# A change to a kernel

A Trainium2 kernel in raw Bass. Each change is traced through the code before it is run; then its result is given, and at the end why.

## The kernel

This version passes the check below. Lines that stand in the diff are not repeated here, as marked.

~~~python
from contextlib import ExitStack
import numpy as np
import concourse.bass as bass
from concourse import mybir
F32 = mybir.dt.float32
F32R = mybir.dt.float32r
I32 = mybir.dt.int32
ALU = mybir.AluOpType
ACT = mybir.ActivationFunctionType
AX_X = mybir.AxisListType.X
P = 128
D = 128
SEQ = 256
BLK = 512
TILES = BLK // P
SEQS = BLK // SEQ
EXPERTS = 8
CHUNKS = 32
TOPK = 2
GAMMA = 0.984375
EPS = 1e-5
LAG = 6
# ... lines 23 to 35 stand in the diff
    gap = chunk[None, :] - chunk[:, None]
    diag = np.where(gap > 0, GAMMA ** (2.0 * np.maximum(gap, 0)), 0.0)
    off = GAMMA ** (2.0 * (gap + P // 2))
    between = np.concatenate([diag, off, diag], axis=1)
    norm = [np.sqrt(sum(GAMMA ** k for k in range(i + 1))) for i in range(3)]
    within = np.zeros((P, P))
    for s in range(P):
        for c in range(2):
            t = 2 * (s // 2) + c
# ... lines 45 to 53 stand in the diff
        ctx.enter_context(nc.allow_non_contiguous_dma(reason="token ids and gate weights: 4-byte elements"))
        def sb(name, shape, dt=F32):
            return ctx.enter_context(nc.sbuf_tensor(name, shape, dt))
        def sem(name):
            return ctx.enter_context(nc.semaphore(name))
        w1_raw = sb("w1_raw", [P, CHUNKS, P])
        w1_hi = sb("w1_hi", [P, CHUNKS, P], F32R)
        w1_lo = sb("w1_lo", [P, CHUNKS, P], F32R)
        w2_sb = sb("w2_sb", [P, CHUNKS, D])
        wa = sb("wa", [P, 3 * D + EXPERTS])
# ... lines 64 to 90 stand in the diff
        att_abs = sb("att_abs", [P, TILES])
        att_den = sb("att_den", [P, TILES])
        att_rden = sb("att_rden", [P, TILES])
        h_mid = sb("h_mid", [P, 2, TILES, D])
        xT = sb("xT", [P, BLK])
        x_hi = sb("x_hi", [P, 2, BLK], F32R)
        x_lo = sb("x_lo", [P, 2, BLK], F32R)
        top = sb("top", [P, TILES, 8])
        top_rel = sb("top_rel", [P, TILES, TOPK])
        top_exp = sb("top_exp", [P, TILES, TOPK])
        top_sum = sb("top_sum", [P, TILES])
        top_rsum = sb("top_rsum", [P, TILES])
        gate = sb("gate", [P, TOPK, TILES])
        gate_all = sb("gate_all", [P, 2, TOPK, BLK])
        zs = sb("zs", [P, ZBUFS, TOPK, BLK])
        g = sb("g", [P, ZBUFS, TOPK, BLK])
        s = sb("s", [P, SBUFS, BLK])
        yT = sb("yT", [P, BLK])
        o = sb("o", [P, TILES, D])
        z = [ctx.enter_context(nc.psum_tensor(f"z{i}", [P, BLK], F32)) for i in range(ZBUFS)]
# ... lines 111 to 126 stand in the diff
        xT_psum, xT_ok, x_hi_ok, x_lo_ok = sem("xT_psum"), sem("xT_ok"), sem("x_hi_ok"), sem("x_lo_ok")
        logits, top_ok, top_rel_ok, top_exp_ok, top_sum_ok, top_rsum_ok, gate_ok = (
            sem(n) for n in ("logits", "top_ok", "top_rel_ok", "top_exp_ok", "top_sum_ok", "top_rsum_ok", "gate_ok"))
        gate_out, gate_in = sem("gate_out"), sem("gate_in")
        z_ok, zs_ok, g_ok, s_ok = sem("z_ok"), sem("zs_ok"), sem("g_ok"), sem("s_ok")
        mixed, yT_ok, y_psum, o_ok, stored = (sem(n) for n in ("mixed", "yT_ok", "y_psum", "o_ok", "stored"))
        def run_blocks(body_of):
            eng, body = body_of
            body(0, 0)
            body(1, 1)
            with eng.Fori(1, blocks // 2 - 1) as j:
                body(j * 2, 0)
                body(j * 2 + 1, 1)
            body(blocks - 2, 0, rows_left=False)
# ... lines 141 to 146 stand in the diff
            def spread_gate(a, par):
                sp.wait_ge(gate_ok, a + 1)
                sp.dma_start(gate_d[par].rearrange("k (t p) -> p k t", p=P), gate[:]).then_inc(gate_out, 16)
                sp.wait_ge(gate_out, a * 16 + 16)
                if not first(a, 2):
                    sp.wait_ge(zs_ok, a * CHUNKS - CHUNKS)
                sp.dma_start(gate_all[:, par], gate_d[par:par + 1].broadcast_to([P, TOPK, BLK])).then_inc(gate_in, 16)
# ... lines 154 to 173 stand in the diff
            def body(b, par, rows_left=True, front_left=True):
                if not first(b):
                    store(b - 1)
                if front_left:
                    spread_gate(b + 1, 1 - par)
            run_blocks((sp, body))
            store(blocks - 1)
            sp.wait_ge(stored, 16 * blocks)
        @block.gpsimd
        def _(pool):
            def take_ids(a):
                if not first(a, 2):
                    pool.wait_ge(rows_gathered, a * (16 * TILES))
                pool.tensor_copy(ids_now[:], ids[:, bass.ds(a * TILES, TILES)]).then_inc(ids_now_ok, 1)
            def await_ids(a):
                pool.wait_ge(ids_now_ok, a + 1)
# ... lines 190 to 203 stand in the diff
            def add(b, c):
                pool.wait_ge(g_ok, b * CHUNKS + (c + 1))
                if not (first(b) and c < SBUFS):
                    pool.wait_ge(mixed, b * CHUNKS + (c - SBUFS + 1))
                pool.tensor_tensor(s[:, c % SBUFS, :], g[:, c % ZBUFS, 0, :], g[:, c % ZBUFS, 1, :],
                                   ALU.add).then_inc(s_ok, 1)
# ... lines 210 to 229 stand in the diff
                    if rows_left and c == POOL_AT["gather"][0]:
                        await_ids(b + 2)
# ... lines 232 to 261 stand in the diff
                    act.wait_ge(y_psum, b)
                act.activation(yT[:], acc[par][:], ACT.Identity, bias=b2_twice[:, 0:1]).then_inc(yT_ok, 1)
            def gelus(b, c):
                act.wait_ge(zs_ok, b * CHUNKS + (c + 1))
                if not (first(b) and c < ZBUFS):
                    act.wait_ge(s_ok, b * CHUNKS + (c - ZBUFS + 1))
# ... lines 268 to 289 stand in the diff
                    gelus(b, c)
                    if c == ACT_AT["yT"] and not first(b):
# ... lines 292 to 334 stand in the diff
                                             ALU.mult, ALU.add, att_sum[:, n:n + 1]).then_inc(att_in_ok, 1)
                dve.tensor_tensor(att[:, r, :], bank[:, 0:SCORE_W], between[:], ALU.mult).then_inc(att_between, 1)
            def att_norm(a):
                dve.wait_ge(att_in_ok, a * TILES + TILES)
                dve.scalar_tensor_tensor(out=att_abs[:], in0=att_sum[:], scalar=-1.0, in1=att_sum[:],
                                         op0=ALU.mult, op1=ALU.max).then_inc(att_abs_ok, 1)
                dve.wait_ge(att_abs_ok, a + 1)
                dve.tensor_scalar(att_den[:], att_abs[:], 1.0, None, ALU.max).then_inc(att_den_ok, 1)
                dve.wait_ge(att_den_ok, a + 1)
                dve.reciprocal(att_rden[:], att_den[:]).then_inc(att_rden_ok, 1)
                dve.wait_ge(att_rden_ok, a + 1)
                for n in range(TILES):
                    here = att[:, n // 2, diagonal(n)]
                    dve.wait_ge(att_between, a * SEQS + (n // 2 + 1))
                    dve.scalar_tensor_tensor(out=here, in0=att_in[:, n, :], scalar=att_rden[:, n:n + 1], in1=here,
                                             op0=ALU.mult, op1=ALU.add).then_inc(att_ok, 1)
            def residual(a, par):
# ... lines 352 to 364 stand in the diff
            def gates(a):
                dve.wait_ge(top_exp_ok, a + 1)
                dve.tensor_tensor(top_sum[:], top_exp[:, :, 0], top_exp[:, :, 1], ALU.add).then_inc(top_sum_ok, 1)
                dve.wait_ge(top_sum_ok, a + 1)
                dve.reciprocal(top_rsum[:], top_sum[:]).then_inc(top_rsum_ok, 1)
                dve.wait_ge(top_rsum_ok, a + 1)
                if not first(a):
                    dve.wait_ge(gate_out, a * 16)
                dve.tensor_tensor(gate[:], top_exp[:].rearrange("p t k -> p k t"),
                                  top_rsum[:].rearrange("p (o t) -> p o t", o=1).broadcast_to([P, TOPK, TILES]),
                                  ALU.mult).then_inc(gate_ok, 1)
            def finish(b, par):
# ... lines 377 to 383 stand in the diff
                    dve.wait_ge(gate_in, b * 16 + 16)
                dve.wait_ge(z_ok, b * CHUNKS + (c + 1))
                if not (first(b) and c < ZBUFS):
# ... lines 387 to 437 stand in the diff
                        att_seq(a, 1)
                    if front_left and c == DVE_AT["att2"]:
# ... lines 440 to 463 stand in the diff
        def _(te):
            def passes(psum, w_hi, w_lo, m_hi, m_lo):
# ... lines 466 to 527 stand in the diff
                if not (first(b) and c < ZBUFS):
                    te.wait_ge(zs_ok, b * CHUNKS + (c - ZBUFS + 1))
                passes(z[c % ZBUFS][:], w1_hi[:, c, :], w1_lo[:, c, :], x_hi[:, par], x_lo[:, par]).then_inc(z_ok, 1)
            def mix(b, par, c):
                te.wait_ge(s_ok, b * CHUNKS + (c + 1))
                if c == 0 and not first(b, 2):
# ... lines 534 to 556 stand in the diff
                a, nxt = b + 1, 1 - par
                for c in range(CHUNKS):
                    if c == 0:
                        te.wait_ge(x_lo_ok, b + 1)
                    hidden(b, par, c)
                    if c >= LAG:
                        mix(b, par, c - LAG)
                    elif not first(b):
                        mix(b - 1, nxt, CHUNKS + c - LAG)
                    if c == PE_AT["yT"] and not first(b):
                        if front_left:
# ... lines 568 to 591 stand in the diff
            y_turn(blocks - 1, o_ok, blocks - 1)
_INS = ["x", "L0_tok_pe", "L0_attn_W", "L0_attn_b", "L0_ffn_Wg", "L0_ffn_W1", "L0_ffn_b1", "L0_ffn_W2", "L0_ffn_b2"]
def kernel(**inputs):
    import concourse.bacc as bacc
    from concourse.bass_utils import run_bass_kernel_spmd
    nc = bacc.Bacc("TRN2", target_bir_lowering=False, num_devices=1)
    arrays = {f"in_{n}": np.ascontiguousarray(inputs[n]) for n in _INS}
    between, within = attention_factors()
    arrays.update(const_between=between, const_within=within, const_ident=np.eye(P, dtype=np.float32))
# ... lines 601 to 607 stand in the diff
~~~

## The check

Each version is built for the chip and then run in the instruction-level simulator with its race detector on. The run must end, and the outputs must be finite and agree with the reference within bounds. A version can fail by a data race, a semaphore race, a deadlock, NaN or inf, wrong values, a read of memory that it has not written, or a refusal by the build. The simulator fills memory that was never written with NaN and refuses most reads of bytes that still belong to an earlier tile.

## Change 1, to the kernel above

~~~diff
--- before.py
+++ after.py
@@ -23,13 +23,16 @@
 ZBUFS = 4
 SBUFS = 8
 SCORE_W = 3 * P
-POOL_AT = {"gather": (2, 4, 6, 8), "ids": 1, "rstd2": 10, "exp": 18, "rstd1": 19}
-DVE_AT = {"v": 1, "att0": 3, "att1": 4, "att2": 5, "out": 8, "h_mid": 9, "stats2": 10, "moments2": 11, "norm2": 14,
-          "x_lo": 17, "stats1": 18, "moments1": 19, "top": 20, "gate": 22, "norm1": 23}
-ACT_AT = {"yT": 4, "x_hi": 15, "xaT": 24, "q": 27, "k": 28}
-PE_AT = {"v": 1, "scores0": 3, "scores1": 4, "yT": 8, "attended": 10, "xT": 17, "logits": 20, "xaT": 26, "q": 28,
-         "k": 29}
-ROW_B1, ROW_BQKV, ROW_B2 = 0, CHUNKS, CHUNKS + 3
+POOL_AT = {"ids": 1, "gather": (2, 4, 6, 8), "rstd": 12, "exp": 20}
+DVE_AT = {"att0": 5, "att1": 6, "att2": 7, "out": 9, "h_mid": 11, "stats": 12, "moments": 13, "norm": 16,
+          "x_lo": 19, "top": 21, "gate": 24}
+ACT_AT = {"q": 0, "k": 1, "yT": 5, "x_hi": 17}
+PE_AT = {"q": 1, "k": 2, "scores0": 5, "scores1": 6, "yT": 9, "attended": 11, "xT": 19, "logits": 22}
+COLS_H, COLS_Q, COLS_K, COLS_V = (slice(n * D, (n + 1) * D) for n in range(4))
+TAB_W = 4 * D
+TAB_HALVES = (slice(0, 5), slice(5, 10))
+TAB_STORE = 2
+ROW_B1, ROW_B2 = 0, CHUNKS
 ROWS = ROW_B2 + EXPERTS
 def attention_factors():
     chunk = np.arange(P) // 2
@@ -45,9 +48,13 @@
             if t >= s:
                 within[s, t] = GAMMA ** (t - s) / norm[1 + s % 2] / np.sqrt(float(D))
     return between.astype(np.float32), within.astype(np.float32)
-def build(nc, tok, pe, w_qkv, b_qkv, w_gate, w1, b1, w2, b2, between_d, within_d, ident_d, out, gate_d):
+def build(nc, tok, pe, w_qkv, b_qkv, w_gate, w1, b1, w2, b2, between_d, within_d, ident_d, out, table_d, gate_d):
     blocks = tok.shape[0] * tok.shape[1] // BLK
     tok_v = tok.rearrange("b (t p) -> p (b t)", p=P)
+    ids_all = pe.shape[0]
+    tab_tiles = -(-ids_all // P)
+    tab_p = ids_all // tab_tiles
+    assert tab_p * tab_tiles == ids_all
     out_v = out.rearrange("b (t p) d -> p (b t) d", p=P)
     ctx = ExitStack()
     with ctx:
@@ -64,27 +71,32 @@
         between = sb("between", [P, SCORE_W])
         within = sb("within", [P, P])
         ident = sb("ident", [P, P])
-        rows = sb("rows", [ROWS, P])
+        small = sb("small", [ROWS, P])
         cols = sb("cols", [P, ROWS])
         b2_sum = sb("b2_sum", [P, 1])
         b2_twice = sb("b2_twice", [P, 1])
-        bv = sb("bv", [P, D])
-        minus_half = sb("minus_half", [P, TILES])
+        b_all = sb("b_all", [P, 3 * D])
+        minus_half = sb("minus_half", [P, tab_tiles])
         warm = sb("warm", [P, TILES])
-        eps = sb("eps", [P, TILES])
+        eps = sb("eps", [P, tab_tiles])
         euler = sb("euler", [P, TILES, TOPK])
+        tab = sb("tab", [tab_p, tab_tiles, TAB_W])
+        tab_stats = sb("tab_stats", [tab_p, tab_tiles, 6])
+        tab_mean_var = sb("tab_mean_var", [tab_p, tab_tiles, 2])
+        tab_var_eps = sb("tab_var_eps", [tab_p, tab_tiles])
+        tab_rstd = sb("tab_rstd", [tab_p, tab_tiles])
+        tab_xn = sb("tab_xn", [tab_p, tab_tiles, D])
+        tab_xnT = sb("tab_xnT", [P, tab_tiles, tab_p])
         ids = sb("ids", [P, blocks * TILES], I32)
         ids_now = sb("ids_now", [P, TILES], I32)
-        h_tok = sb("h_tok", [P, 2, TILES, D])
+        rows = sb("rows", [P, 2, TILES, TAB_W])
         stats = sb("stats", [P, TILES, 6])
         mean_var = sb("mean_var", [P, TILES, 2])
         var_eps = sb("var_eps", [P, TILES])
         rstd = sb("rstd", [P, TILES])
         xn = sb("xn", [P, TILES, D])
-        xaT = sb("xaT", [P, BLK])
         qT = sb("qT", [P, BLK])
         kT = sb("kT", [P, BLK])
-        v_sb = sb("v_sb", [P, TILES, D])
         att_in = sb("att_in", [P, TILES, P])
         att = sb("att", [P, SEQS, SCORE_W])
         att_sum = sb("att_sum", [P, TILES])
@@ -111,16 +123,20 @@
         acc = [ctx.enter_context(nc.psum_tensor(f"acc{i}", [P, BLK], F32)) for i in range(2)]
         even = ctx.enter_context(nc.psum_tensor("even", [P, BLK], F32))
         odd = ctx.enter_context(nc.psum_tensor("odd", [P, BLK], F32))
-        wa_in, w1_in, w2_in, const_in, rows_in = (sem(n) for n in ("wa_in", "w1_in", "w2_in", "const_in", "rows_in"))
+        wa_in, w1_in, w2_in, ident_in, const_in, small_in = (
+            sem(n) for n in ("wa_in", "w1_in", "w2_in", "ident_in", "const_in", "small_in"))
+        tab_stats_ok, tab_moments, tab_var_eps_ok, tab_rstd_ok, tab_normed, tab_xT_psum, tab_xT_ok = (
+            sem(n) for n in ("tab_stats_ok", "tab_moments", "tab_var_eps_ok", "tab_rstd_ok", "tab_normed", "tab_xT_psum", "tab_xT_ok"))
+        pe_in = [sem("pe_in_0"), sem("pe_in_1")]
+        tab_psum, tab_ok, tab_stored = sem("tab_psum"), sem("tab_ok"), sem("tab_stored")
         w1_hi_ok, w1_lo_ok = sem("w1_hi_ok"), sem("w1_lo_ok")
         warmed = sem("warmed")
         cols_psum, cols_ok, b2_ok, b2_twice_ok, pool_consts = (
             sem(n) for n in ("cols_psum", "cols_ok", "b2_ok", "b2_twice_ok", "pool_consts"))
         first_ids_in, ids_in, ids_now_ok, rows_gathered = sem("first_ids_in"), sem("ids_in"), sem("ids_now_ok"), sem("rows_gathered")
-        ln = [{n: sem(f"ln{w}_{n}") for n in ("stats", "moments", "var_eps", "rstd", "normed")} for w in (1, 2)]
-        xaT_psum, xaT_ok = sem("xaT_psum"), sem("xaT_ok")
-        q_psum, q_ok, k_psum, k_ok, v_psum, v_ok = (
-            sem(n) for n in ("q_psum", "q_ok", "k_psum", "k_ok", "v_psum", "v_ok"))
+        stats_ok, moments_ok, var_eps_ok, rstd_ok, normed = (
+            sem(n) for n in ("stats_ok", "moments_ok", "var_eps_ok", "rstd_ok", "normed"))
+        q_psum, q_ok, k_psum, k_ok = (sem(n) for n in ("q_psum", "q_ok", "k_psum", "k_ok"))
         scores, att_in_ok, att_abs_ok, att_den_ok, att_rden_ok, att_between, att_ok = (
             sem(n) for n in ("scores", "att_in_ok", "att_abs_ok", "att_den_ok", "att_rden_ok", "att_between", "att_ok"))
         attended, h_mid_ok = sem("attended"), sem("h_mid_ok")
@@ -141,6 +157,8 @@
             body(blocks - 1, 1, rows_left=False, front_left=False)
         def first(b, n=1):
             return isinstance(b, int) and b < n
+        def tab_bank(j):
+            return (acc[0], acc[1], odd, z[3])[j % 4]
         block = ctx.enter_context(nc.Block())
         @block.sync
         def _(sp):
@@ -154,20 +172,24 @@
             def store(b):
                 sp.wait_ge(o_ok, b + 1)
                 sp.dma_start(out_v[:, bass.ds(b * TILES, TILES), :], o[:]).then_inc(stored, 16)
-            sp.dma_start(ids[:, 0:TILES], tok_v[:, 0:TILES]).then_inc(first_ids_in, 16)
-            sp.dma_start(ident[:], ident_d).then_inc(const_in, 16)
+            pe_v, table_v = (x.rearrange("(p j) n -> p j n", j=tab_tiles) for x in (pe, table_d))
+            for half in TAB_HALVES:
+                sp.dma_start(tab[:, half, COLS_H], pe_v[:, half, :]).then_inc(pe_in[half.start > 0], 16)
+            sp.dma_start(ident[:], ident_d).then_inc(ident_in, 16)
             sp.dma_start(wa[:, 0:3 * D], w_qkv).then_inc(wa_in, 16)
             sp.dma_start(wa[:, 3 * D:], w_gate).then_inc(wa_in, 16)
-            sp.dma_start(rows[ROW_BQKV:ROW_B2, :], b_qkv.rearrange("(r d) -> r d", d=P)).then_inc(rows_in, 16)
-            sp.dma_start(rows[ROW_B1:ROW_BQKV, :], b1.rearrange("e (c f) -> (e c) f", f=P)).then_inc(rows_in, 16)
-            sp.dma_start(rows[ROW_B2:ROWS, :], b2).then_inc(rows_in, 16)
-            sp.dma_start(bv[:], b_qkv[2 * D:3 * D].rearrange("(o d) -> o d", o=1).broadcast_to([P, D])
-                         ).then_inc(const_in, 16)
+            sp.dma_start(b_all[:], b_qkv.rearrange("(o d) -> o d", o=1).broadcast_to([P, 3 * D])).then_inc(const_in, 16)
+            sp.dma_start(small[ROW_B1:ROW_B2, :], b1.rearrange("e (c f) -> (e c) f", f=P)).then_inc(small_in, 16)
+            sp.dma_start(small[ROW_B2:ROWS, :], b2).then_inc(small_in, 16)
             sp.dma_start(between[:], between_d).then_inc(const_in, 16)
             sp.dma_start(within[:], within_d).then_inc(const_in, 16)
-            sp.wait_ge(rows_gathered, 16 * TILES)
+            sp.dma_start(ids[:, 0:TILES], tok_v[:, 0:TILES]).then_inc(first_ids_in, 16)
             sp.dma_start(w1_raw[:].rearrange("p (e c) f -> p e (c f)", e=EXPERTS),
                          w1.rearrange("e d f -> d e f")).then_inc(w1_in, 16)
+            for j in range(0, tab_tiles, TAB_STORE):
+                sp.wait_ge(tab_ok, j + TAB_STORE)
+                sp.dma_start(table_v[:, j:j + TAB_STORE, :], tab[:, j:j + TAB_STORE, :]).then_inc(tab_stored, 16)
+            sp.wait_ge(rows_gathered, 16 * TILES)
             sp.dma_start(ids[:, TILES:], tok_v[:, TILES:]).then_inc(ids_in, 16)
             sp.dma_start(w2_sb[:], w2.rearrange("e (c f) d -> f (e c) d", f=P)).then_inc(w2_in, 16)
             spread_gate(0, 0)
@@ -190,14 +212,14 @@
                 if not first(a, 2):
                     pool.wait_ge(h_mid_ok, a - 1)
             def gather(a, par, t):
-                pool.indirect_dma_start(out=h_tok[:, par, t, :], out_offset=None, in_=pe,
+                pool.indirect_dma_start(out=rows[:, par, t, :], out_offset=None, in_=table_d,
                                         in_offset=bass.IndirectOffsetOnAxis(ap=ids_now[:, t:t + 1], axis=0)
                                         ).then_inc(rows_gathered, 16)
-            def rstd_of(w, a):
-                pool.wait_ge(ln[w]["moments"], a * TILES + TILES)
-                pool.tensor_tensor(var_eps[:], mean_var[:, :, 1], eps[:], ALU.add).then_inc(ln[w]["var_eps"], 1)
-                pool.wait_ge(ln[w]["var_eps"], a + 1)
-                pool.tensor_tensor(rstd[:], var_eps[:], minus_half[:], ALU.pow).then_inc(ln[w]["rstd"], 1)
+            def rstd_of(a):
+                pool.wait_ge(moments_ok, a * TILES + TILES)
+                pool.tensor_tensor(var_eps[:], mean_var[:, :, 1], eps[:, 0:TILES], ALU.add).then_inc(var_eps_ok, 1)
+                pool.wait_ge(var_eps_ok, a + 1)
+                pool.tensor_tensor(rstd[:], var_eps[:], minus_half[:, 0:TILES], ALU.pow).then_inc(rstd_ok, 1)
             def exps(a):
                 pool.wait_ge(top_rel_ok, a + 1)
                 pool.tensor_tensor(top_exp[:], euler[:], top_rel[:], ALU.pow).then_inc(top_exp_ok, 1)
@@ -210,20 +232,27 @@
             pool.memset(minus_half[:], -0.5).then_inc(pool_consts, 1)
             pool.memset(eps[:], EPS).then_inc(pool_consts, 1)
             pool.memset(euler[:], float(np.e)).then_inc(pool_consts, 1)
+            pool.wait_ge(pool_consts, 3)
+            for n, half in enumerate(TAB_HALVES):
+                pool.wait_ge(tab_moments, half.stop)
+                pool.tensor_tensor(tab_var_eps[:, half], tab_mean_var[:, half, 1], eps[0:tab_p, half], ALU.add
+                                   ).then_inc(tab_var_eps_ok, 1)
+                pool.wait_ge(tab_var_eps_ok, n + 1)
+                pool.tensor_tensor(tab_rstd[:, half], tab_var_eps[:, half], minus_half[0:tab_p, half], ALU.pow
+                                   ).then_inc(tab_rstd_ok, 1)
             pool.wait_ge(first_ids_in, 16)
             take_ids(0)
             await_ids(0)
+            pool.wait_ge(tab_stored, 16 * (tab_tiles // TAB_STORE))
             for t in range(TILES):
                 gather(0, 0, t)
-            rstd_of(0, 0)
             pool.wait_ge(ids_in, 16)
             pool.wait_ge(rows_gathered, 16 * TILES)
             take_ids(1)
             await_ids(1)
             for t in range(TILES):
                 gather(1, 1, t)
-            rstd_of(1, 0)
-            rstd_of(0, 1)
+            rstd_of(0)
             exps(0)
             def body(b, par, rows_left=True, front_left=True):
                 for c in range(CHUNKS):
@@ -232,30 +261,25 @@
                     add(b, c)
                     if rows_left and c == POOL_AT["ids"]:
                         take_ids(b + 2)
-                    if rows_left and c == POOL_AT["rstd1"]:
-                        rstd_of(0, b + 2)
                     if rows_left and c in POOL_AT["gather"]:
                         gather(b + 2, par, POOL_AT["gather"].index(c))
-                    if front_left and c == POOL_AT["rstd2"]:
-                        rstd_of(1, b + 1)
+                    if front_left and c == POOL_AT["rstd"]:
+                        rstd_of(b + 1)
                     if front_left and c == POOL_AT["exp"]:
                         exps(b + 1)
             run_blocks((pool, body))
         @block.scalar
         def _(act):
-            b1_col, b_col = cols[:, ROW_B1:ROW_BQKV], cols[:, ROW_BQKV:ROW_B2]
+            b1_col = cols[:, ROW_B1:ROW_B2]
             def round_off(dst, src, done):
                 act.activation(dst, src, ACT.Copy).then_inc(done, 1)
-            def xa_copy(a):
-                act.wait_ge(xaT_psum, a + 1)
-                act.activation(xaT[:], odd[:], ACT.Copy).then_inc(xaT_ok, 1)
-            def project(a, psum, psum_ok, dst, ok, bias):
-                act.wait_ge(psum_ok, a + 1)
-                act.activation(dst[:], psum[:], ACT.Identity, bias=bias).then_inc(ok, 1)
+            def copy(dst, bank, ready, count, done):
+                act.wait_ge(ready, count)
+                act.activation(dst, bank[:], ACT.Copy).then_inc(done, 1)
             def x_high(a, par):
                 act.wait_ge(xT_psum, a + 1)
-                round_off(x_hi[:, par, :], odd[:], x_hi_ok)
-                act.activation(xT[:], odd[:], ACT.Copy).then_inc(xT_ok, 1)
+                round_off(x_hi[:, par, :], even[:], x_hi_ok)
+                act.activation(xT[:], even[:], ACT.Copy).then_inc(xT_ok, 1)
             def y_bias(b, par):
                 act.wait_ge(mixed, b * CHUNKS + CHUNKS)
                 if not first(b):
@@ -268,22 +292,22 @@
                 act.activation(g[:, c % ZBUFS], zs[:, c % ZBUFS], ACT.Gelu,
                                bias=b1_col[:, c:c + 1]).then_inc(g_ok, 1)
             act.wait_ge(pool_consts, 3)
-            act.activation(warm[:], eps[:], ACT.Gelu).then_inc(warmed, 1)
+            act.activation(warm[:], eps[:, 0:TILES], ACT.Gelu).then_inc(warmed, 1)
             act.wait_ge(cols_psum, 1)
             act.activation(cols[:], even[:, 0:ROWS], ACT.Copy).then_inc(cols_ok, 1)
-            act.wait_ge(cols_ok, 1)
-            xa_copy(0)
+            for n, at in enumerate(range(0, tab_tiles, 4)):
+                tiles = min(4, tab_tiles - at)
+                act.wait_ge(tab_xT_psum, n + 1)
+                act.activation(tab_xnT[:, at:at + tiles, :],
+                               z[n][:, 0:tiles * tab_p].rearrange("p (j r) -> p j r", j=tiles), ACT.Copy
+                               ).then_inc(tab_xT_ok, 1)
             act.wait_ge(w1_in, 16)
             for e in range(EXPERTS):
                 part = slice(e * CHUNKS // EXPERTS, (e + 1) * CHUNKS // EXPERTS)
                 round_off(w1_hi[:, part], w1_raw[:, part], w1_hi_ok)
-                if e == 0:
-                    project(0, even, q_psum, qT, q_ok, b_col[:, 0:1])
-                    project(0, odd, k_psum, kT, k_ok, b_col[:, 1:2])
+            copy(qT[:], even, q_psum, 1, q_ok)
+            copy(kT[:], odd, k_psum, 1, k_ok)
             x_high(0, 0)
-            xa_copy(1)
-            project(1, even, q_psum, qT, q_ok, b_col[:, 0:1])
-            project(1, odd, k_psum, kT, k_ok, b_col[:, 1:2])
             act.wait_ge(b2_twice_ok, 1)
             def body(b, par, rows_left=True, front_left=True):
                 for c in range(CHUNKS):
@@ -292,43 +316,36 @@
                         y_bias(b - 1, 1 - par)
                     if front_left and c == ACT_AT["x_hi"]:
                         x_high(b + 1, 1 - par)
-                    if rows_left and c == ACT_AT["xaT"]:
-                        xa_copy(b + 2)
-                    if rows_left and c == ACT_AT["q"]:
-                        project(b + 2, even, q_psum, qT, q_ok, b_col[:, 0:1])
-                    if rows_left and c == ACT_AT["k"]:
-                        project(b + 2, odd, k_psum, kT, k_ok, b_col[:, 1:2])
+                    if front_left and c == ACT_AT["q"]:
+                        copy(qT[:], even, q_psum, b + 2, q_ok)
+                    if front_left and c == ACT_AT["k"]:
+                        copy(kT[:], odd, k_psum, b + 2, k_ok)
             run_blocks((act, body))
             y_bias(blocks - 1, 1)
         @block.vector
         def _(dve):
-            def statistics(w, a, src, ready, count):
-                dve.wait_ge(ready, count)
+            def statistics(a, par):
+                dve.wait_ge(h_mid_ok, a + 1)
                 for t in range(TILES):
-                    dve.bn_stats(stats[:, t, :], src[:, t, :]).then_inc(ln[w]["stats"], 1)
-            def await_statistics(w, a):
-                dve.wait_ge(ln[w]["stats"], a * TILES + TILES)
-            def moments(w, a):
+                    dve.bn_stats(stats[:, t, :], h_mid[:, par, t, :]).then_inc(stats_ok, 1)
+            def await_statistics(a):
+                dve.wait_ge(stats_ok, a * TILES + TILES)
+            def moments(a):
                 for t in range(TILES):
-                    dve.bn_aggr(mean_var[:, t, :], stats[:, t, :]).then_inc(ln[w]["moments"], 1)
-            def normalise(w, a, src):
-                dve.wait_ge(ln[w]["rstd"], a + 1)
+                    dve.bn_aggr(mean_var[:, t, :], stats[:, t, :]).then_inc(moments_ok, 1)
+            def normalise(a, par):
+                dve.wait_ge(rstd_ok, a + 1)
                 for t in range(TILES):
-                    dve.tensor_scalar(xn[:, t, :], src[:, t, :], mean_var[:, t, 0:1], rstd[:, t:t + 1],
-                                      ALU.subtract, ALU.mult).then_inc(ln[w]["normed"], 1)
+                    dve.tensor_scalar(xn[:, t, :], h_mid[:, par, t, :], mean_var[:, t, 0:1], rstd[:, t:t + 1],
+                                      ALU.subtract, ALU.mult).then_inc(normed, 1)
             def low(dst, psum, hi, hi_ok, count, done):
                 dve.wait_ge(hi_ok, count)
                 dve.tensor_tensor(dst, psum, hi.bitcast(F32), ALU.subtract).then_inc(done, 1)
-            def v_bias(a):
-                dve.wait_ge(v_psum, a + 1)
-                dve.tensor_tensor(v_sb[:], even[:].rearrange("p (t d) -> p t d", t=TILES),
-                                  bv[:].rearrange("p (o d) -> p o d", o=1).broadcast_to([P, TILES, D]), ALU.add
-                                  ).then_inc(v_ok, 1)
             def diagonal(n):
                 at = (n % 2) * 2 * P
                 return slice(at, at + P)
             def att_seq(a, r):
-                bank = (odd, even)[r]
+                bank = (even, odd)[r]
                 dve.wait_ge(scores, a * SEQS + (r + 1))
                 for n in (2 * r, 2 * r + 1):
                     dve.tensor_tensor_reduce(att_in[:, n, :], bank[:, diagonal(n)], within[:], 1.0, 0.0,
@@ -352,13 +369,13 @@
                 dve.wait_ge(attended, a + 1)
                 if not first(a, 2):
                     dve.wait_ge(o_ok, a - 1)
-                dve.tensor_tensor(h_mid[:, par], even[:].rearrange("p (t d) -> p t d", t=TILES), h_tok[:, par],
+                dve.tensor_tensor(h_mid[:, par], odd[:].rearrange("p (t d) -> p t d", t=TILES), rows[:, par, :, COLS_H],
                                   ALU.add).then_inc(h_mid_ok, 1)
             def await_logits(a):
                 dve.wait_ge(logits, a + 1)
             def top_two(a):
                 for t in range(TILES):
-                    dve.max(top[:, t, :], even[:, t * EXPERTS:(t + 1) * EXPERTS]).then_inc(top_ok, 1)
+                    dve.max(top[:, t, :], odd[:, t * EXPERTS:(t + 1) * EXPERTS]).then_inc(top_ok, 1)
                 dve.wait_ge(top_ok, a * TILES + TILES)
                 dve.tensor_tensor(top_rel[:], top[:, :, 0:TOPK], top[:, :, 0:1].broadcast_to([P, TILES, TOPK]),
                                   ALU.subtract).then_inc(top_rel_ok, 1)
@@ -377,7 +394,7 @@
                 dve.wait_ge(y_psum, b + 1)
                 if not first(b):
                     dve.wait_ge(stored, b * 16)
-                dve.tensor_tensor(o[:], odd[:].rearrange("p (t d) -> p t d", t=TILES), h_mid[:, par],
+                dve.tensor_tensor(o[:], even[:].rearrange("p (t d) -> p t d", t=TILES), h_mid[:, par],
                                   ALU.add).then_inc(o_ok, 1)
             def scale(b, par, c):
                 if c == 0:
@@ -387,51 +404,54 @@
                     dve.wait_ge(g_ok, b * CHUNKS + (c - ZBUFS + 1))
                 both = z[c % ZBUFS][:].rearrange("p (o n) -> p o n", o=1).broadcast_to([P, TOPK, BLK])
                 dve.tensor_tensor(zs[:, c % ZBUFS], both, gate_all[:, par], ALU.mult).then_inc(zs_ok, 1)
-            statistics(0, 0, h_tok[:, 0], rows_gathered, 16 * TILES)
-            await_statistics(0, 0)
-            moments(0, 0)
-            normalise(0, 0, h_tok[:, 0])
+            for n, half in enumerate(TAB_HALVES):
+                dve.wait_ge(pe_in[n], 16)
+                for j in range(half.start, half.stop):
+                    dve.bn_stats(tab_stats[:, j, :], tab[:, j, COLS_H]).then_inc(tab_stats_ok, 1)
+                dve.wait_ge(tab_stats_ok, half.stop)
+                for j in range(half.start, half.stop):
+                    dve.bn_aggr(tab_mean_var[:, j, :], tab_stats[:, j, :]).then_inc(tab_moments, 1)
+            for n, half in enumerate(TAB_HALVES):
+                dve.wait_ge(tab_rstd_ok, n + 1)
+                for j in range(half.start, half.stop):
+                    dve.tensor_scalar(tab_xn[:, j, :], tab[:, j, COLS_H], tab_mean_var[:, j, 0:1],
+                                      tab_rstd[:, j:j + 1], ALU.subtract, ALU.mult).then_inc(tab_normed, 1)
+            dve.wait_ge(const_in, 48)
+            for j in range(tab_tiles):
+                dve.wait_ge(tab_psum, j + 1)
+                dve.tensor_tensor(tab[:, j, D:], tab_bank(j)[0:tab_p, 0:3 * D], b_all[0:tab_p, :], ALU.add
+                                  ).then_inc(tab_ok, 1)
             dve.wait_ge(cols_ok, 1)
             dve.reduce_sum(b2_sum[:], cols[:, ROW_B2:ROWS], AX_X).then_inc(b2_ok, 1)
             dve.wait_ge(b2_ok, 1)
             dve.tensor_scalar(b2_twice[:], b2_sum[:], float(TOPK), None, ALU.mult).then_inc(b2_twice_ok, 1)
-            dve.wait_ge(const_in, 64)
             def w1_low(e):
                 part = slice(e * CHUNKS // EXPERTS, (e + 1) * CHUNKS // EXPERTS)
                 low(w1_lo[:, part], w1_raw[:, part], w1_hi[:, part], w1_hi_ok, e + 1, w1_lo_ok)
             for e in range(EXPERTS):
                 w1_low(e)
-            v_bias(0)
             att_seq(0, 0)
             att_seq(0, 1)
             att_norm(0)
             residual(0, 0)
-            statistics(1, 0, h_mid[:, 0], h_mid_ok, 1)
-            await_statistics(1, 0)
-            moments(1, 0)
-            normalise(1, 0, h_mid[:, 0])
-            statistics(0, 1, h_tok[:, 1], rows_gathered, 2 * 16 * TILES)
-            await_statistics(0, 1)
-            moments(0, 1)
-            low(x_lo[:, 0], odd[:], x_hi[:, 0], xT_ok, 1, x_lo_ok)
-            normalise(0, 1, h_tok[:, 1])
+            statistics(0, 0)
+            await_statistics(0)
+            moments(0)
+            normalise(0, 0)
+            low(x_lo[:, 0], even[:], x_hi[:, 0], xT_ok, 1, x_lo_ok)
             await_logits(0)
             top_two(0)
             gates(0)
             def body(b, par, rows_left=True, front_left=True):
                 a, nxt = b + 1, 1 - par
                 for c in range(CHUNKS):
-                    if front_left and c == DVE_AT["moments2"]:
-                        await_statistics(1, a)
-                    if rows_left and c == DVE_AT["moments1"]:
-                        await_statistics(0, b + 2)
+                    if front_left and c == DVE_AT["moments"]:
+                        await_statistics(a)
                     if front_left and c == DVE_AT["top"]:
                         await_logits(a)
                     scale(b, par, c)
                     if c == DVE_AT["out"] and not first(b):
                         finish(b - 1, nxt)
-                    if front_left and c == DVE_AT["v"]:
-                        v_bias(a)
                     if front_left and c == DVE_AT["att0"]:
                         att_seq(a, 0)
                     if front_left and c == DVE_AT["att1"]:
@@ -440,24 +460,18 @@
                         att_norm(a)
                     if front_left and c == DVE_AT["h_mid"]:
                         residual(a, nxt)
-                    if front_left and c == DVE_AT["stats2"]:
-                        statistics(1, a, h_mid[:, nxt], h_mid_ok, a + 1)
-                    if front_left and c == DVE_AT["moments2"]:
-                        moments(1, a)
-                    if front_left and c == DVE_AT["norm2"]:
-                        normalise(1, a, h_mid[:, nxt])
+                    if front_left and c == DVE_AT["stats"]:
+                        statistics(a, nxt)
+                    if front_left and c == DVE_AT["moments"]:
+                        moments(a)
+                    if front_left and c == DVE_AT["norm"]:
+                        normalise(a, nxt)
                     if front_left and c == DVE_AT["x_lo"]:
-                        low(x_lo[:, nxt], odd[:], x_hi[:, nxt], xT_ok, a + 1, x_lo_ok)
+                        low(x_lo[:, nxt], even[:], x_hi[:, nxt], xT_ok, a + 1, x_lo_ok)
                     if front_left and c == DVE_AT["top"]:
                         top_two(a)
                     if front_left and c == DVE_AT["gate"]:
                         gates(a)
-                    if rows_left and c == DVE_AT["stats1"]:
-                        statistics(0, b + 2, h_tok[:, par], rows_gathered, b * (16 * TILES) + 3 * 16 * TILES)
-                    if rows_left and c == DVE_AT["moments1"]:
-                        moments(0, b + 2)
-                    if rows_left and c == DVE_AT["norm1"]:
-                        normalise(0, b + 2, h_tok[:, par])
             run_blocks((dve, body))
             finish(blocks - 1, 1)
         @block.tensor
@@ -466,62 +480,51 @@
                 te.matmul(psum, w_hi, m_hi, start=True, stop=False)
                 te.matmul(psum, w_hi, m_lo, start=False, stop=False)
                 return te.matmul(psum, w_lo, m_hi, start=False, stop=True)
-            def turn(normed, bank, done):
-                te.wait_ge(*normed)
+            def turn(bank, tile_of, done):
                 for t in range(TILES):
-                    tr = te.transpose(bank[:, t * P:(t + 1) * P], xn[:, t, :], ident[:])
+                    tr = te.transpose(bank[:, t * P:(t + 1) * P], tile_of(t), ident[:])
                 tr.then_inc(done, 1)
-            def xa_turn(a):
+            def q_turn(a, par):
+                te.wait_ge(rows_gathered, a * (16 * TILES) + 16 * TILES)
                 if not first(a):
                     te.wait_ge(x_lo_ok, a)
-                turn((ln[0]["normed"], a * TILES + TILES), odd, xaT_psum)
-            def query(a):
-                te.wait_ge(xaT_ok, a + 1)
+                turn(even, lambda t: rows[:, par, t, COLS_Q], q_psum)
+            def k_turn(a, par):
                 if not first(a):
                     te.wait_ge(top_rel_ok, a)
-                te.matmul(even[:], wa[:, 0:D], xaT[:], start=True, stop=True).then_inc(q_psum, 1)
-            def key(a):
-                te.matmul(odd[:], wa[:, D:2 * D], xaT[:], start=True, stop=True).then_inc(k_psum, 1)
-            def value(a):
-                te.wait_ge(q_ok, a + 1)
-                for t in range(TILES):
-                    tok_t = slice(t * P, (t + 1) * P)
-                    mm = te.matmul(even[:, tok_t], xaT[:, tok_t], wa[:, 2 * D:3 * D], start=True, stop=True)
-                mm.then_inc(v_psum, 1)
+                turn(odd, lambda t: rows[:, par, t, COLS_K], k_psum)
             def score(a, r):
                 if r == 0:
-                    te.wait_ge(k_ok, a + 1)
-                else:
-                    te.wait_ge(v_ok, a + 1)
-                bank, at = (odd, even)[r], r * SEQ
+                    te.wait_ge(q_ok, a + 1)
+                te.wait_ge(k_ok, a + 1)
+                bank, at = (even, odd)[r], r * SEQ
                 te.matmul(bank[:, 0:2 * P], kT[:, at:at + P], qT[:, at:at + 2 * P], start=True, stop=True)
                 te.matmul(bank[:, 2 * P:3 * P], kT[:, at + P:at + 2 * P], qT[:, at + P:at + 2 * P],
                           start=True, stop=True).then_inc(scores, 1)
             def y_turn(b, bank_read, count):
                 te.wait_ge(bank_read, count)
                 te.wait_ge(yT_ok, b + 1)
-                for t in range(TILES):
-                    tr = te.transpose(odd[:, t * P:(t + 1) * P], yT[:, t * P:(t + 1) * P], ident[:])
-                tr.then_inc(y_psum, 1)
-            def attend(a):
+                turn(even, lambda t: yT[:, t * P:(t + 1) * P], y_psum)
+            def attend(a, par):
                 te.wait_ge(att_ok, a * TILES + TILES)
                 for r in range(SEQS):
                     at, t0 = r * SEQ, 2 * r
-                    te.matmul(even[:, at:at + P], att[:, r, 0:P], v_sb[:, t0, :], start=True, stop=True)
-                    te.matmul(even[:, at + P:at + 2 * P], att[:, r, P:2 * P], v_sb[:, t0, :], start=True, stop=False)
-                    mm = te.matmul(even[:, at + P:at + 2 * P], att[:, r, 2 * P:3 * P], v_sb[:, t0 + 1, :],
-                                   start=False, stop=True)
+                    v0, v1 = rows[:, par, t0, COLS_V], rows[:, par, t0 + 1, COLS_V]
+                    te.matmul(odd[:, at:at + P], att[:, r, 0:P], v0, start=True, stop=True)
+                    te.matmul(odd[:, at + P:at + 2 * P], att[:, r, P:2 * P], v0, start=True, stop=False)
+                    mm = te.matmul(odd[:, at + P:at + 2 * P], att[:, r, 2 * P:3 * P], v1, start=False, stop=True)
                 mm.then_inc(attended, 1)
             def x_turn(a):
                 if not first(a, 2):
                     te.wait_ge(o_ok, a - 1)
-                turn((ln[1]["normed"], a * TILES + TILES), odd, xT_psum)
+                te.wait_ge(normed, a * TILES + TILES)
+                turn(even, lambda t: xn[:, t, :], xT_psum)
             def logit(a):
                 te.wait_ge(xT_ok, a + 1)
                 te.wait_ge(h_mid_ok, a + 1)
                 for t in range(TILES):
                     tok_t = slice(t * P, (t + 1) * P)
-                    mm = te.matmul(even[:, t * EXPERTS:(t + 1) * EXPERTS], xT[:, tok_t], wa[:, 3 * D:],
+                    mm = te.matmul(odd[:, t * EXPERTS:(t + 1) * EXPERTS], xT[:, tok_t], wa[:, 3 * D:],
                                    start=True, stop=True)
                 mm.then_inc(logits, 1)
             def hidden(b, par, c):
@@ -534,23 +537,31 @@
                     te.wait_ge(yT_ok, b - 1)
                 te.matmul(acc[par][:], w2_sb[:, c, :], s[:, c % SBUFS, :], start=c == 0, stop=c == CHUNKS - 1
                           ).then_inc(mixed, 1)
-            te.wait_ge(const_in, 64)
-            te.wait_ge(rows_in, 48)
-            te.transpose(even[:, 0:ROWS], rows[:], ident[0:ROWS, 0:ROWS]).then_inc(cols_psum, 1)
-            xa_turn(0)
+            te.wait_ge(ident_in, 16)
+            te.wait_ge(small_in, 32)
+            te.transpose(even[:, 0:ROWS], small[:], ident[0:ROWS, 0:ROWS]).then_inc(cols_psum, 1)
+            for n, at in enumerate(range(0, tab_tiles, 4)):
+                for j in range(at, min(at + 4, tab_tiles)):
+                    te.wait_ge(tab_normed, j + 1)
+                    tr = te.transpose(z[n][:, (j - at) * tab_p:(j - at + 1) * tab_p], tab_xn[:, j, :],
+                                      ident[0:tab_p, 0:tab_p])
+                tr.then_inc(tab_xT_psum, 1)
             te.wait_ge(wa_in, 32)
+            for j in range(tab_tiles):
+                te.wait_ge(tab_xT_ok, j // 4 + 1)
+                if j >= 4:
+                    te.wait_ge(tab_ok, j - 3)
+                te.matmul(tab_bank(j)[0:tab_p, 0:3 * D], tab_xnT[:, j, :], wa[:, 0:3 * D], start=True, stop=True
+                          ).then_inc(tab_psum, 1)
             te.wait_ge(cols_ok, 1)
-            query(0)
-            key(0)
-            value(0)
+            q_turn(0, 0)
+            te.wait_ge(tab_ok, tab_tiles)
+            k_turn(0, 0)
             score(0, 0)
             score(0, 1)
-            attend(0)
+            attend(0, 0)
             x_turn(0)
             logit(0)
-            xa_turn(1)
-            query(1)
-            key(1)
             te.wait_ge(w1_lo_ok, EXPERTS)
             te.wait_ge(w2_in, 16)
             def body(b, par, rows_left=True, front_left=True):
@@ -568,24 +579,20 @@
                             y_turn(b - 1, att_between, a * SEQS + 1)
                         else:
                             y_turn(b - 1, x_lo_ok, b + 1)
-                    if front_left and c == PE_AT["v"]:
-                        value(a)
+                    if front_left and c == PE_AT["q"]:
+                        q_turn(a, nxt)
+                    if front_left and c == PE_AT["k"]:
+                        k_turn(a, nxt)
                     if front_left and c == PE_AT["scores0"]:
                         score(a, 0)
                     if front_left and c == PE_AT["scores1"]:
                         score(a, 1)
                     if front_left and c == PE_AT["attended"]:
-                        attend(a)
+                        attend(a, nxt)
                     if front_left and c == PE_AT["xT"]:
                         x_turn(a)
                     if front_left and c == PE_AT["logits"]:
                         logit(a)
-                    if rows_left and c == PE_AT["xaT"]:
-                        xa_turn(a + 1)
-                    if rows_left and c == PE_AT["q"]:
-                        query(a + 1)
-                    if rows_left and c == PE_AT["k"]:
-                        key(a + 1)
             run_blocks((te, body))
             for c in range(CHUNKS - LAG, CHUNKS):
                 mix(blocks - 1, 1, c)
@@ -601,7 +608,8 @@
     args = [nc.dram_tensor(n, a.shape, mybir.dt.from_np(a.dtype), kind="ExternalInput").ap() for n, a in arrays.items()]
     shape = (*inputs["x"].shape, D)
     out = nc.dram_tensor("out_h", shape, F32, kind="ExternalOutput").ap()
+    table_d = nc.dram_tensor("row_q_k_v_by_id", (inputs["L0_tok_pe"].shape[0], TAB_W), F32, kind="Internal").ap()
     gate_d = nc.dram_tensor("gate_by_token", (2, TOPK, BLK), F32, kind="Internal").ap()
-    build(nc, *args, out, gate_d)
+    build(nc, *args, out, table_d, gate_d)
     r = run_bass_kernel_spmd(nc, [arrays], core_ids=[0])
     return r.results[0]["out_h"]
~~~

### Trace

**Step 1. Hunks in order.**
- Constants: the AT tables are re-timed. COLS_H/Q/K/V, TAB_W=512, TAB_HALVES (0:5, 5:10) and TAB_STORE=2 are new. ROWS becomes 32+8=40.
- build: adds `table_d`, `tab_tiles`, `tab_p` and an assert.
- SBUF: adds `tab*`, `rows` [P,2,4,512], `b_all` and `small`; removes `xaT`, `v_sb`, `bv`, `h_tok`.
- Semaphores: ident_in, small_in, pe_in[2] and tab_*; a single layer-norm set remains.
- `tab_bank`: acc0, acc1, odd, z3.
- SP: table loads and stores. Pool: rstd for the table, and gathers from `table_d`.
- ACT: copies of xnT, q and k; `act.wait_ge(cols_ok, 1)` goes.
- DVE: table statistics and bias; the even/odd roles are swapped.
- PE: table transposes and matmuls, q_turn, k_turn, attend from `rows`.
- kernel(): Internal DRAM table.

**Step 2. Shapes.** The halves end at 10, so `tab_tiles` has to be 10. The size of `pe` is not printed. The assert guards divisibility, and tab_p ≤ 128. Four transposes use 4·tab_p ≤ 512 columns, one bank. The matmul output is 384 columns, also one bank. `small` is [40,128], with DMAs to rows 0:32 and 32:40, and its transpose fills `even[:, 0:40]`.

**Step 3. Does SBUF fit?** Bytes per partition, taking tab_p=128:
- w1_raw, w1_hi, w1_lo and w2: 65536. The constants from wa to euler add 6472, giving 72008.
- tab 20480, tab_stats 240, mean_var 80, var/rstd 80, tab_xn 5120, tab_xnT 5120: 103128.
- ids_now 16, rows 16384, stats to rstd 160, xn/qT/kT 6144: 125832.
- att_in 2048, att 3072, att_* 64, h_mid 4096, xT 2048, x_hi/x_lo 8192: 145352.
- top to gate 256, gate_all 8192, zs/g/s 49152, yT/o 4096: 207048.

The Trainium skill's SBUF page leaves about 208 KiB = 212992 after the DMA scratch. The remaining 5944 bytes must hold `ids` (16 bytes per block) and padding. The block count is not printed; only about 370 blocks would overflow.

**Step 4. Table front end.** SP loads both halves, with `pe_in[half.start > 0]` picking 0 then 1. DVE waits pe_in[n], issues five bn_stats, waits tab_stats_ok 5 then 10, and issues bn_aggr. Pool waits pool_consts 3 and tab_moments 5 then 10, and orders var_eps before pow through tab_var_eps_ok 1, 2. DVE waits tab_rstd_ok 1, 2 before reading `tab_rstd`. That also orders its earlier mean_var writes, so the stale-scalar hazard on VectorE is closed. No wait here depends on anything later.

**Step 5. Table PSUM.** PE waits ident_in 16 and small_in 32 (two DMAs). Transposes fill z0 (j 0–3), z1 (4–7) and z2 (8, 9), each behind tab_normed j+1. ACT reads z[n] after tab_xT_psum n+1, while PE works on another bank. Matmul j waits tab_xT_ok j//4+1. At j=4 it reuses acc0 and waits tab_ok 1, which is j=0 evacuated. At j=9 it reuses acc1 and waits tab_ok 6, which is j=5. No bank is shared in flight. DVE first waits const_in 48: b_all, between and within make exactly three DMAs.

**Step 6. Table to DRAM and back.** SP stores tiles 0–1 after tab_ok 2, and the last pair after tab_ok 10. H columns are safe because DVE waited on pe_in before it raised tab_ok. Pool waits tab_stored 16·5=80 before any gather. Load and store both map id = p·10+j. Could SP block its own feeders? wa, b_all, small, ident and the first ids are all issued before the tab_ok waits. w1 is too, and ids[:,4:] follows rows_gathered 64, which needs the first ids and the table stores, all issued before that wait.

**Step 7. Removed cols_ok wait on ACT.** Gelu reads `b1_col` from cols, which ACT itself wrote. Is anything ordering them? DVE waits cols_ok 1, then b2_ok, and raises b2_twice_ok. ACT waits `b2_twice_ok, 1` before the body. Closed.

**Step 8. First block.** q_turn(0) writes even after cols_ok. k_turn(0) writes odd after tab_ok 10. ACT copies each, and score(0,0) and score(0,1) wait q_ok and k_ok 1. attend overwrites odd after att_ok 4, by which time DVE has read both score banks. x_turn(0) overwrites even after normed 4, which follows from the same chain. logit(0) uses odd after h_mid_ok 1.

**Step 9. Bank even in the loop, a=b+1.** q_turn(a) waits x_lo_ok a, so block a−1's xT is consumed by DVE and, through xT_ok, by ACT. score(a,0) waits q_ok. y_turn(b−1) waits att_between 2a+1, the last read of seq 0, which is now on even. x_turn(a) waits o_ok a−1=b, the finish(b−1) read. Last body: y_turn waits x_lo_ok b+1. The tail y_turn waits o_ok blocks−1. Each reuse has its reader.

**Step 10. Bank odd.** k_turn(a) waits top_rel_ok a, which sits after all four max reads. score(a,1) waits k_ok. attend waits att_ok. logit waits h_mid_ok a+1. y no longer goes here.

**Step 11. Slot reuse in rows.** Gather b+2 overwrites block b's slot. Its readers are now q_turn, k_turn and attend on PE and residual on DVE. The guard is `pool.wait_ge(h_mid_ok, a - 1)` = b+1, raised by residual(b) after attended b+1. The TensorE page states that matmuls complete in program order, so attended also covers the two turns. `await_ids(b + 2)` stands before the first gather. In body 0 it waits h_mid_ok 1. Counts: q_turn(a) needs 64(a+1), and take_ids(b+2) demands 64(b+2) before new gathers start, so increments of two blocks never mix.

**Step 12. Deadlock from the new timing?**
- ACT at c=0 does gelus(b,0), then waits for PE's q_turn after hidden(b,1) and mix(b−1,27). These need only last-block results.
- ACT c=1 waits for k_turn after hidden(b,2) and mix(b−1,28), likewise.
- Pool c=12 waits for moments at DVE 13. scale(b,13) needs g_ok 10 (block-relative) and hidden(b,13); both are reachable with s_ok 13.
- ACT c=17 waits for PE 19. hidden(b,19) needs zs 16, mix(b,13) needs s 14, and norm at DVE 16 is done.
- DVE waits for logits before scale(b,21). PE 22 needs zs 19 and s 17.
- Pool c=20 waits for top at DVE 21, where scale needs g_ok 18. The gate at 24 needs g_ok 21, which Pool's add(b,20) already required.
- DVE 11 waits for attend at PE 11; mix(b,5) needs s 6. finish at DVE 9 waits for PE 9, with yT from ACT 5.

Every wait points at reachable work.

**Step 13. Other reuse and values.** qT/kT(a) are rewritten after q_psum/k_psum(a), behind score(a−1) on PE. xn(a) follows attended(a), behind x_turn(a−1). att(a) follows scores(a), behind attend(a−1). The transposed q and k equal the old projections, biases included. v is token-major as v_sb was, and COLS_H is the raw row that the residual needs.

**Step 14. Weighing.** No fault was found. The riskiest new access is the gather over `rows`, which PE now reads too. It is closed by the h_mid_ok a−1 wait through attended. Residual doubt lies in the unprinted size of `pe` and the narrow SBUF margin. The forecast is a pass.

Verdict before the run: it passes the check (chance of passing: 88 in 100).

### Result

The version passed the check.

## Why change 1 passed

A near version failed with a data race:

~~~text
RaceCondition: Single-core race (core 0)
READ(eps) without proper synchronization with prior op WRITE(eps) which is Pool instruction #6, but this READ is only synchronized with Pool instructions through #4.
Prior Instruction I-166 :  PL Memset out=[dt.float32@eps_set:[[10, 128], [1, 10]]] mode=Const constant=925353388  update:S[pool_consts]++1
Current Instruction I-169 :  PL TensorTensor wait:S[tab_moments]>=5 out=[dt.float32@tab_var_eps_set:[[10, 125], [1, 5]]] in=[dt.float32@tab_mean_var_set+1:[[20, 125], [2, 5]], dt.float32@eps_set:[[10, 125], [1, 5]]] op=AluOpType.add  update:S[tab_var_eps_ok]++1
~~~

From that version to this one:

~~~diff
--- before.py
+++ after.py
@@ -233,4 +233,5 @@
             pool.memset(eps[:], EPS).then_inc(pool_consts, 1)
             pool.memset(euler[:], float(np.e)).then_inc(pool_consts, 1)
+            pool.wait_ge(pool_consts, 3)
             for n, half in enumerate(TAB_HALVES):
                 pool.wait_ge(tab_moments, half.stop)
~~~

The easiest break is at the start of the Pool stream. The change puts the table's `tab_var_eps` and `tab_rstd` work right after the memsets of `minus_half` and `eps`, ahead of `take_ids(0)` and `await_ids(0)`. In the earlier passing kernel `rstd_of(0, 0)` came after `await_ids(0)`, a wait on a later Pool instruction's increment, which likely ordered the memsets too.

Here `pool.wait_ge(pool_consts, 3)` does that job. Three memsets raise the semaphore once each, so 3 means that all are complete.

The near version lacks only this line. Its message names the pair: I-166, the `eps` Memset (Pool #6), and I-169, the TensorTensor add that waits only for `S[tab_moments]>=5` and is synchronized with Pool through #4. `tab_moments` comes from DVE and does not cover that memset. The later `pow` reads `minus_half`; the message reports nothing on it.

The deciding rule comes from the message: Pool program order does not count as synchronization between a write and a later read. The remaining reuse is guarded as well: `h_mid_ok` for `rows`, `tab_ok` for the table banks, `tab_stored` before the gathers.

On a chip. No chip run of this version is shown, and a pass in the simulator leaves that open.

The trace in hindsight. The forecast was right. Step 4 decided it with "Pool waits pool_consts 3", though it passed over the line as a count and never asked what reads `eps` and `minus_half` without it; step 14 ranked the `rows` gather as riskier. The SBUF sum of 207048 bytes and the 5944 left recount correctly, at the assumed 128 table partitions; the near message shows 125. The pass settles the two doubts of step 14 for the checker: the size of `pe` and the fit in SBUF. Step 2 inferred ten table tiles from the halves, and the near message's `eps` row of 10 confirms it.

To carry over. When work on Pool is moved ahead of the wait that used to follow its constant memsets, check that each reader of those constants still has a semaphore wait covering them, since queue order alone is not accepted.
